# A change to a kernel

A Trainium2 kernel in raw Bass for eight cores. Each change is traced through the code before it is run; then its result is given, and at the end why.

## The inputs

From the reference program:

~~~python
kernel_name = 'mk_recurrent_d1_jaxref_1024_746985'
def setup_inputs(seed: int = 0):
    np.random.seed(seed)
    _w = jnp.asarray
    def _L0_attn_setup():
        import jax, jax.numpy as jnp
        import numpy as np
        N, B, C = (288, 64, 1024)
        H = 16
        P_PER_TASK = 4
        NUM_TASKS = 7
        def _prompt_mask(n, p, num_tasks, dtype):
            P = (num_tasks + 1) * p
            r = jnp.arange(n)[:, None]
            c = jnp.arange(n)[None, :]
            blocked = (c < P) & ~((r < P) & (r >= c // p * p))
            return jnp.where(blocked, -jnp.inf, 0.0).astype(dtype)
        key = jax.random.key(seed)
        k1, k2, k3 = jax.random.split(key, 3)
        x = jax.random.normal(k1, (N, B, C), dtype=jnp.float32)
        Wqkv = jax.random.normal(k2, (3 * C, C), dtype=jnp.float32) * 0.02
        bqkv = jnp.zeros((3 * C,), dtype=jnp.float32)
        Wproj = jax.random.normal(k3, (C, C), dtype=jnp.float32) * 0.02
        bproj = jnp.zeros((C,), dtype=jnp.float32)
        return {'x': x, 'Wqkv': Wqkv, 'bqkv': bqkv, 'Wproj': Wproj, 'bproj': bproj}
    _L0_attn_in = _L0_attn_setup()
    def _L0_ffn_setup():
        import jax, jax.numpy as jnp
        import numpy as np
        B, S, D_IN, D_OUT, N_COMP = (4, 2048, 1024, 1024, 8)
        key = jax.random.key(seed)
        kx, ksw, kcw = jax.random.split(key, 3)
        sel_lim = (6.0 / (D_IN + D_OUT * N_COMP)) ** 0.5
        comp_lim = (6.0 / (D_OUT + D_IN)) ** 0.5
        return {'x': jax.random.normal(kx, (B, S, D_IN), dtype=jnp.float32), 'sel_w': jax.random.uniform(ksw, (D_OUT * N_COMP, D_IN), minval=-sel_lim, maxval=sel_lim, dtype=jnp.float32), 'sel_b': jnp.zeros((D_OUT * N_COMP,), dtype=jnp.float32), 'comp_w': jax.random.uniform(kcw, (N_COMP, D_OUT, D_IN), minval=-comp_lim, maxval=comp_lim, dtype=jnp.float32), 'comp_b': jnp.zeros((N_COMP, D_OUT), dtype=jnp.float32)}
    _L0_ffn_in = _L0_ffn_setup()
    _d = {
        "L0_attn_x": _L0_attn_in["x"],
        "L0_attn_Wqkv": _L0_attn_in["Wqkv"],
        "L0_attn_bqkv": _L0_attn_in["bqkv"],
        "L0_attn_Wproj": _L0_attn_in["Wproj"],
        "L0_attn_bproj": _L0_attn_in["bproj"],
        "L0_ffn_sel_w": _L0_ffn_in["sel_w"],
        "L0_ffn_sel_b": _L0_ffn_in["sel_b"],
        "L0_ffn_comp_w": _L0_ffn_in["comp_w"],
        "L0_ffn_comp_b": _L0_ffn_in["comp_b"],
    }
    _x0 = _d["L0_attn_x"]
    _d["L0_attn_x"] = jax.random.normal(jax.random.fold_in(jax.random.key(seed), 1), (4, 4096, 1024), dtype=_x0.dtype)
    del _x0
    return _d
~~~

## The kernel

This version passes the check below.

~~~python
import numpy as np
from contextlib import ExitStack
import concourse.bass as bass
import concourse.mybir as mybir
from concourse.bass_utils import run_bass_kernel_spmd
F32 = mybir.dt.float32
BF16 = mybir.dt.bfloat16
U16 = mybir.dt.uint16
AF = mybir.ActivationFunctionType
ALU = mybir.AluOpType
AX = mybir.AxisListType
NCORES = 8
NSEQ = 4
IBC = 512
NT = 16
CM = 1024
KC = 8
NC = 8
HD = 64
SCALE = float(HD) ** -0.5
NCOMP = 8
NXT = 7
NRING = 8
NQKV = 96
NH = 128
NPIECE = 24 + 2 * 64 + 8
def half_of(h):
    return h // 16, (h // 2) % 8, h % 2
def cmp_steps(h):
    oc, w, half = half_of(h)
    return oc * 14 + (w - 1) * 2 + half + 1
def av_unit(h):
    j = (h - 6) // 3
    return j if h >= 6 and h % 3 == 0 and j < 32 else None
def proj_after(h):
    if h == NH - 1:
        return [5, 6, 7]
    return [(h - 107) // 4] if h >= 107 and (h - 107) % 4 == 0 else []
def group_order():
    groups = []
    for h in range(NH):
        groups += [("s", h), ("c", h)]
        for oc in proj_after(h):
            groups += [("p", 2 * oc), ("p", 2 * oc + 1)]
    return groups
def piece_order():
    pieces = [("q", i) for i in range(24)]
    for kind, at in group_order():
        if at % 2 == 0:
            pieces.append((kind, at // 2))
    return pieces
GROUPS = group_order()
PIECES = piece_order()
GROUP_AT = {g: i for i, g in enumerate(GROUPS)}
PIECE_AT = {g: i for i, g in enumerate(PIECES)}
def gate_at(h):
    g = h - 18
    if g < 0 or g % 16 > 1:
        return None
    return g // 16, g % 16
def qkv_unit(c, comp, tb):
    if c < 2:
        return tb * 6 + c * 3 + comp
    return 24 + (c - 2) * 12 + comp * 4 + tb
def build_program():
    nc = bass.Bass("TRN2", target_bir_lowering=False)
    x_h = nc.dram_tensor("x", [NSEQ, IBC, CM], F32, kind="ExternalInput").ap()
    w_h = nc.dram_tensor("w", [NPIECE, 128, 1024], F32, kind="ExternalInput").ap()
    xf_h = nc.dram_tensor("xf", [NC, 128, 2048], F32, kind="ExternalInput").ap()
    bt_h = nc.dram_tensor("btab", [128, 160], F32, kind="ExternalInput").ap()
    aw_h = nc.dram_tensor("awgt", [2, 2, 16, NSEQ, IBC], BF16, kind="Internal").ap()
    out_h = nc.dram_tensor("out", [NC, 128, 2048], F32, kind="ExternalOutput").ap()
    es0 = ExitStack()
    es_q = ExitStack()
    es_g = ExitStack()
    es_x = ExitStack()
    es_r = ExitStack()
    def sb(es, name, shape, dt):
        return es.enter_context(nc.sbuf_tensor(name, shape, dt))
    xnT = sb(es0, "xnT", [128, KC, 2048], BF16)
    ring = sb(es0, "ring", [128, NRING, KC, 128], BF16)
    Mx = sb(es0, "Mx", [128, 2, 1024], F32)
    Cb = sb(es0, "Cb", [128, 2, 1024], BF16)
    mask = sb(es0, "mask", [128, 2, 1024], U16)
    Aw = sb(es0, "Aw", [128, 1024], BF16)
    smd = sb(es0, "smd", [128, 1024], F32)
    smm = sb(es0, "smm", [128, 256], F32)
    smz = sb(es0, "smz", [128, 256], F32)
    smr = sb(es0, "smr", [128, 256], F32)
    abuf = sb(es0, "abuf", [128, 2, 2048], BF16)
    P2 = sb(es0, "P2", [128, 2048], BF16)
    T1 = sb(es0, "T1", [128, 1024], F32)
    ident = sb(es0, "ident", [128, 128], BF16)
    Zr = sb(es0, "Zr", [128, 62], BF16)
    bt = sb(es0, "bt", [128, 160], F32)
    eps_t = sb(es0, "eps_t", [128, 1], F32)
    bn6 = sb(es0, "bn6", [128, 2, 12], F32)
    mv = sb(es0, "mv", [128, NT, 2], F32)
    std = sb(es0, "std", [128, NT], F32)
    rstd = sb(es0, "rstd", [128, NT], F32)
    nmr = sb(es0, "nmr", [128, NT], F32)
    vA = sb(es0, "vA", [128, NC + 1, 2048], BF16)
    vT = vA[:, 1:NC + 1, :]
    attnT = vA[:, 0:NC, :]
    qk = sb(es_q, "qk", [128, 3, 2, 2048], BF16)
    prod = sb(es_q, "prod", [128, 2, 2048], BF16)
    es_q.close()
    Fg = sb(es_g, "Fg", [128, NC, 2, 1024], BF16)
    xt = sb(es_x, "xt", [128, NXT, CM], F32)
    xnb = sb(es_x, "xnb", [128, 2, CM], BF16)
    es_x.close()
    xre = sb(es_r, "xre", [128, 8, 1024], F32)
    es_r.close()
    es_g.close()
    outs = abuf[:].rearrange("p a f -> p (a f)").bitcast(F32).rearrange("p (a f) -> p a f", a=2)
    psum = [es0.enter_context(nc.psum_tensor(f"slot{i}", [128, 1024], F32)) for i in range(3)]
    aux = es0.enter_context(nc.psum_tensor("aux", [128, 1024], F32))
    def qkv_bank(u):
        return psum[(u % 6) // 2][:, (u % 2) * 512:(u % 2) * 512 + 512]
    def slot(kind, at):
        return psum[GROUP_AT[kind, at] % 3]
    def aux_bank(i):
        return aux[:, (i % 2) * 512:(i % 2) * 512 + 512]
    def sem(name):
        return es0.enter_context(nc.semaphore(name))
    const_ok = sem("const_ok")
    aw_out = sem("aw_out")
    ab_in = [sem("ab_in0"), sem("ab_in1")]
    bt_in = sem("bt_in")
    x_in = [sem(f"x_in{i}") for i in range(NXT)]
    stat_ok = sem("stat_ok")
    var_ok = sem("var_ok")
    std_ok = sem("std_ok")
    rsq_ok = sem("rsq_ok")
    rs_ok = sem("rs_ok")
    xn_ok = sem("xn_ok")
    tr_pe = sem("tr_pe")
    tr_out = sem("tr_out")
    w_in = [sem(f"w_in{i}") for i in range(NRING)]
    qkv_pe = sem("qkv_pe")
    qkv_out = sem("qkv_out")
    prod_ok = sem("prod_ok")
    sc_pe = sem("sc_pe")
    sm_step = sem("sm_step")
    dif_ok = sem("dif_ok")
    exp_ok = sem("exp_ok")
    a_ok = sem("a_ok")
    s_pe = sem("s_pe")
    c_pe = sem("c_pe")
    s0_out = sem("s0_out")
    c_out = sem("c_out")
    mask_ok = sem("mask_ok")
    max_ok = sem("max_ok")
    cp_ok = sem("cp_ok")
    p2_ok = sem("p2_ok")
    t1_ok = sem("t1_ok")
    av_ok = sem("av_ok")
    xr_in = [sem(f"xr_in{i}") for i in range(8)]
    fg_ok = sem("fg_ok")
    proj_pe = sem("proj_pe")
    gate_ok = sem("gate_ok")
    out_ok = sem("out_ok")
    o_done = [sem("o_done0"), sem("o_done1")]
    def rows_of(t):
        return t // 4, slice((t % 4) * 128, (t % 4) * 128 + 128)
    def sync_program(e):
        for t in range(NT):
            nn, rows = rows_of(t)
            if t >= NXT:
                e.wait_ge(xn_ok, t - NXT + 1)
            e.dma_start(out=xt[:, t % NXT, :], in_=x_h[nn, rows, :]).then_inc(x_in[t % NXT], 16)
            if t == 3:
                e.dma_start(out=bt[:], in_=bt_h).then_inc(bt_in, 16)
        e.wait_ge(tr_pe, NT)
        for p in range(8):
            load_rows(e, p)
        e.wait_ge(a_ok, 1)
        for bq in range(4):
            for n2 in range(2):
                e.dma_start(out=aw_h[n2, :, :, :, bq * 128:bq * 128 + 128].rearrange("a h m b -> (a h) m b"),
                            in_=Aw[bq * 32:bq * 32 + 32, n2 * 512:n2 * 512 + 512].rearrange("p (m b) -> p m b", m=NSEQ)
                            ).then_inc(aw_out, 16)
        e.wait_ge(aw_out, 128)
        for j in range(32):
            c, n = j // 4, j % 4
            if j >= 2:
                e.wait_ge(p2_ok, j - 1)
            for hh in range(2):
                e.dma_start(out=abuf[hh * 64:hh * 64 + 64, j % 2, :],
                            in_=aw_h[n // 2, n % 2, 2 * c + hh].rearrange("m b -> (m b)").unsqueeze(0).broadcast_to(
                                (64, 2048))).then_inc(ab_in[j % 2], 16)
        for p in range(14):
            store_rows(e, p)
            if p < 8:
                load_rows(e, p + 8)
        store_rows(e, 14)
        store_rows(e, 15)
        e.wait_ge(o_done[0], 16 * 8)
        e.wait_ge(o_done[1], 16 * 8)
    def load_rows(e, p):
        e.dma_start(out=xre[:, p % 8, :],
                    in_=xf_h[p // 2, :, (p % 2) * 1024:(p % 2) * 1024 + 1024]).then_inc(xr_in[p % 8], 16)
    def store_rows(e, p):
        e.wait_ge(out_ok, p + 1)
        e.dma_start(out=out_h[p // 2, :, (p % 2) * 1024:(p % 2) * 1024 + 1024],
                    in_=outs[:, p % 2, :]).then_inc(o_done[p % 2], 16)
    def tensor_program(e):
        def weight(i):
            return ring[:, i % NRING]
        def weight_wait(i):
            e.wait_ge(w_in[i % NRING], 16 * (i // NRING + 1))
        def tile_transposes(t):
            e.wait_ge(xn_ok, t + 1)
            if t >= 2:
                e.wait_ge(tr_out, t - 1)
            bank = aux_bank(t).bitcast(BF16)
            for k in range(KC):
                tr = e.transpose(bank[:, k * 128:(k + 1) * 128], xnb[:, t % 2, k * 128:(k + 1) * 128], ident[:])
            tr.then_inc(tr_pe, 1)
        def qkv_matmuls(c, comp, tb):
            u, i = qkv_unit(c, comp, tb), c * 3 + comp
            if u >= 6:
                e.wait_ge(qkv_out, u - 5)
            for k in range(KC):
                mm = e.matmul(qkv_bank(u), weight(i)[:, k, :], xnT[:, k, tb * 512:(tb + 1) * 512],
                              start=(k == 0), stop=(k == KC - 1))
            mm.then_inc(qkv_pe, 1)
        def score_matmuls(j):
            c, n = j // 4, j % 4
            e.wait_ge(prod_ok, j + 1)
            pj = prod[:, j % 2, :].rearrange("p (m b) -> p m b", m=NSEQ)
            row = (n % 2) * 16 + 2 * c
            for bq in range(4):
                mm = e.matmul(aux[bq * 32:bq * 32 + 32, (n // 2) * 512:(n // 2) * 512 + 512],
                              Zr[:, 30 - row:62 - row], pj[:, :, bq * 128:bq * 128 + 128],
                              start=(c == 0 and n % 2 == 0), stop=(c == NC - 1 and n % 2 == 1))
            mm.then_inc(sc_pe, 1)
        def slot_wait(kind, at):
            g = GROUP_AT[kind, at] - 3
            if g < 0:
                return
            kind, at = GROUPS[g]
            if kind == "c":
                e.wait_ge(c_out, at + 1)
            elif kind == "p":
                e.wait_ge(gate_ok, at + 1)
            elif half_of(at)[1] == 0:
                e.wait_ge(s0_out, half_of(at)[0] * 2 + at % 2 + 1)
            else:
                e.wait_ge(max_ok, cmp_steps(at))
        def half_matmuls(kind, at, rows):
            i = PIECE_AT[kind, at // 2]
            if at % 2 == 0:
                weight_wait(i)
            slot_wait(kind, at)
            ps = slot(kind, at)
            for q in range(2):
                tok = (at % 2) * 1024 + q * 512
                for k in range(KC):
                    mm = e.matmul(ps[:, q * 512:(q + 1) * 512], weight(i)[:, k, :], rows[:, k, tok:tok + 512],
                                  start=(k == 0), stop=(k == KC - 1))
            return mm
        e.wait_ge(const_ok, 6)
        for t in range(4):
            tile_transposes(t)
        for tb in range(4):
            e.wait_ge(tr_out, 4 * tb + 4)
            for i in range(6):
                if tb == 0:
                    weight_wait(i)
                qkv_matmuls(i // 3, i % 3, tb)
                if tb < 3 and i in (1, 2, 4, 5):
                    tile_transposes(4 * tb + 4 + (1, 2, 4, 5).index(i))
        for c in range(2, NC):
            for comp in range(3):
                weight_wait(c * 3 + comp)
                for tb in range(4):
                    qkv_matmuls(c, comp, tb)
                    at = comp * 4 + tb
                    if c == 2 and at % 3 == 2:
                        score_matmuls(2 * (at // 3))
                        score_matmuls(2 * (at // 3) + 1)
                    elif at % 3 == 2:
                        score_matmuls((c - 1) * 4 + at // 3)
        e.wait_ge(qkv_out, NQKV)
        for h in range(NH):
            half_matmuls("s", h, xnT).then_inc(s_pe, 1)
            if h == 0:
                score_matmuls(28)
                score_matmuls(29)
            half_matmuls("c", h, xnT).then_inc(c_pe, 1)
            if h == 0:
                score_matmuls(30)
                score_matmuls(31)
            for oc in proj_after(h):
                if oc == 0:
                    e.wait_ge(av_ok, 32)
                for half in range(2):
                    half_matmuls("p", 2 * oc + half, attnT).then_inc(proj_pe, 1)
    def scalar_program(e):
        def square_root(t):
            e.wait_ge(var_ok, t + 1)
            e.activation(std[:, t:t + 1], mv[:, t, 1:2], AF.Sqrt, bias=eps_t[:]).then_inc(std_ok, 1)
        def normalize(t):
            e.wait_ge(rs_ok, t + 1)
            if t >= 2:
                e.wait_ge(tr_pe, t - 1)
            e.activation(xnb[:, t % 2, :], xt[:, t % NXT, :], AF.Identity, scale=rstd[:, t:t + 1],
                         bias=nmr[:, t:t + 1]).then_inc(xn_ok, 1)
        def qkv_evict(c, comp, tb):
            u = qkv_unit(c, comp, tb)
            e.wait_ge(qkv_pe, u + 1)
            if comp < 2 and c >= 3:
                e.wait_ge(prod_ok, (c - 2) * 4)
            dst = vT[:, c, tb * 512:(tb + 1) * 512] if comp == 2 else qk[:, c % 3, comp, tb * 512:(tb + 1) * 512]
            e.activation(dst, qkv_bank(u), AF.Identity, bias=bt[:, c * 3 + comp:c * 3 + comp + 1]).then_inc(qkv_out, 1)
        def ffn_evict(h):
            oc, w, half = half_of(h)
            if w == 0:
                e.wait_ge(s_pe, h + 1)
                if oc:
                    e.wait_ge(max_ok, cmp_steps(h - 2))
                col = 24 + oc * 8
                e.activation(Mx[:, half, :], slot("s", h)[:], AF.Identity,
                             bias=bt[:, col:col + 1]).then_inc(s0_out, 1)
                dst = Fg[:, oc, half, :]
            else:
                if cmp_steps(h) > 2:
                    e.wait_ge(cp_ok, cmp_steps(h) - 2)
                dst = Cb[:, cmp_steps(h) % 2, :]
            e.wait_ge(c_pe, h + 1)
            col = 88 + oc * 8 + w
            e.activation(dst, slot("c", h)[:], AF.Identity, bias=bt[:, col:col + 1]).then_inc(c_out, 1)
        def gate(oc, half):
            e.wait_ge(cp_ok, oc * 14 + 12 + half + 1)
            e.activation(Fg[:, oc, half, :], Fg[:, oc, half, :], AF.Silu).then_inc(fg_ok, 1)
        e.wait_ge(const_ok, 6)
        square_root(0)
        for t in range(4):
            square_root(t + 1)
            normalize(t)
        e.wait_ge(bt_in, 16)
        for tb in range(4):
            for i in range(6):
                if tb < 3 and i in (0, 1, 3, 4):
                    t = 4 * tb + 4 + (0, 1, 3, 4).index(i)
                    if t + 1 < NT:
                        square_root(t + 1)
                    normalize(t)
                qkv_evict(i // 3, i % 3, tb)
        for c in range(2, NC):
            for comp in range(3):
                for tb in range(4):
                    qkv_evict(c, comp, tb)
        for h in range(NH):
            ffn_evict(h)
            if h == 1:
                e.wait_ge(dif_ok, 1)
                e.activation(smd[:], smd[:], AF.Exp, scale=SCALE).then_inc(exp_ok, 1)
            if gate_at(h):
                gate(*gate_at(h))
        gate(7, 0)
        gate(7, 1)
    def vector_program(e):
        def statistics(t):
            b = bn6[:, t % 2, :]
            e.wait_ge(x_in[t % NXT], 16 * (t // NXT + 1))
            if t >= 2:
                e.wait_ge(var_ok, t - 1)
            e.bn_stats(b[:, 0:6], xt[:, t % NXT, 0:512]).then_inc(stat_ok, 1)
            e.bn_stats(b[:, 6:12], xt[:, t % NXT, 512:1024]).then_inc(stat_ok, 1)
            e.wait_ge(stat_ok, 2 * t + 2)
            e.bn_aggr(mv[:, t, :], b).then_inc(var_ok, 1)
        def inverse_root(t):
            e.wait_ge(std_ok, t + 1)
            e.reciprocal(rstd[:, t:t + 1], std[:, t:t + 1]).then_inc(rsq_ok, 1)
            e.wait_ge(rsq_ok, t + 1)
            e.scalar_tensor_tensor(out=nmr[:, t:t + 1], in0=mv[:, t, 0:1], scalar=-1.0, in1=rstd[:, t:t + 1],
                                   op0=ALU.mult, op1=ALU.mult).then_inc(rs_ok, 1)
        def tile_evict(t):
            e.wait_ge(tr_pe, t + 1)
            e.tensor_copy(out=xnT[:, :, t * 128:(t + 1) * 128],
                          in_=aux_bank(t).bitcast(BF16).rearrange("p (k b) -> p k b", k=KC)).then_inc(tr_out, 1)
        def products(j):
            c, n = j // 4, j % 4
            e.wait_ge(qkv_out, qkv_unit(c, 1, 3) + 1)
            if j >= 2:
                e.wait_ge(sc_pe, j - 1)
            q_n = qk[:, c % 3, 0, n * 512:(n + 1) * 512].unsqueeze(1).broadcast_to((128, NSEQ, 512))
            e.tensor_tensor(out=prod[:, j % 2, :].rearrange("p (m b) -> p m b", m=NSEQ),
                            in0=qk[:, c % 3, 1, :].rearrange("p (m b) -> p m b", m=NSEQ),
                            in1=q_n, op=ALU.mult).then_inc(prod_ok, 1)
        def by_m(tile):
            return tile[:].rearrange("p (a m b) -> p a m b", a=2, m=NSEQ)
        def by_b(tile):
            return tile[:].rearrange("p (a m b) -> p a b m", a=2, m=NSEQ)
        def over_m(tile):
            return tile[:].rearrange("p (a b) -> p a b", a=2).unsqueeze(2).broadcast_to((128, 2, NSEQ, 128))
        def softmax_head():
            e.wait_ge(sc_pe, 32)
            e.tensor_reduce(out=smm[:], in_=by_b(aux), axis=AX.X, op=ALU.max).then_inc(sm_step, 1)
            e.wait_ge(sm_step, 1)
            e.tensor_tensor(out=by_m(smd), in0=by_m(aux), in1=over_m(smm), op=ALU.subtract).then_inc(dif_ok, 1)
        def softmax_tail():
            e.wait_ge(exp_ok, 1)
            e.tensor_reduce(out=smz[:], in_=by_b(smd), axis=AX.X, op=ALU.add).then_inc(sm_step, 1)
            e.wait_ge(sm_step, 2)
            e.reciprocal(smr[:], smz[:]).then_inc(sm_step, 1)
            e.wait_ge(sm_step, 3)
            e.tensor_tensor(out=by_m(Aw), in0=by_m(smd), in1=over_m(smr), op=ALU.mult).then_inc(a_ok, 1)
        def compare(h):
            oc, w, half = half_of(h)
            n = cmp_steps(h)
            ps = slot("s", h)
            col = 24 + oc * 8 + w
            e.wait_ge(s_pe, h + 1)
            if w == 1:
                e.wait_ge(s0_out, oc * 2 + half + 1)
            else:
                e.wait_ge(max_ok, n - 2)
            if n > 2:
                e.wait_ge(cp_ok, n - 2)
            e.scalar_tensor_tensor(out=mask[:, n % 2, :], in0=ps[:], scalar=bt[:, col:col + 1], in1=Mx[:, half, :],
                                   op0=ALU.add, op1=ALU.is_gt).then_inc(mask_ok, 1)
            e.wait_ge(mask_ok, n)
            e.scalar_tensor_tensor(out=Mx[:, half, :], in0=ps[:], scalar=bt[:, col:col + 1], in1=Mx[:, half, :],
                                   op0=ALU.add, op1=ALU.max).then_inc(max_ok, 1)
        def choose(h):
            oc, w, half = half_of(h)
            n = cmp_steps(h)
            e.wait_ge(c_out, h + 1)
            e.wait_ge(mask_ok, n)
            if n > 2:
                e.wait_ge(cp_ok, n - 2)
            e.copy_predicated(out=Fg[:, oc, half, :], mask=mask[:, n % 2, :],
                              data=Cb[:, n % 2, :]).then_inc(cp_ok, 1)
        def weigh_values(j):
            c, n = j // 4, j % 4
            e.wait_ge(ab_in[j % 2], 32 * (j // 2 + 1))
            if j:
                e.wait_ge(t1_ok, j)
            e.tensor_tensor(out=P2[:], in0=abuf[:, j % 2, :], in1=vT[:, c, :], op=ALU.mult).then_inc(p2_ok, 1)
            e.wait_ge(p2_ok, j + 1)
            if j:
                e.wait_ge(av_ok, j)
            e.tensor_tensor(out=T1[:], in0=P2[:, 0:1024], in1=P2[:, 1024:2048], op=ALU.add).then_inc(t1_ok, 1)
            e.wait_ge(t1_ok, j + 1)
            e.tensor_tensor(out=attnT[:, c, n * 512:(n + 1) * 512], in0=T1[:, 0:512], in1=T1[:, 512:1024],
                            op=ALU.add).then_inc(av_ok, 1)
        def epilogue(p):
            oc, half = p // 2, p % 2
            if p >= 2:
                e.wait_ge(o_done[p % 2], 16 * (p // 2))
            e.wait_ge(proj_pe, p + 1)
            e.wait_ge(fg_ok, p + 1)
            e.scalar_tensor_tensor(out=outs[:, p % 2, :], in0=slot("p", p)[:], scalar=bt[:, 152 + oc:153 + oc],
                                   in1=Fg[:, oc, half, :], op0=ALU.add, op1=ALU.mult).then_inc(gate_ok, 1)
            e.wait_ge(gate_ok, p + 1)
            e.wait_ge(xr_in[p % 8], 16 * (p // 8 + 1))
            e.tensor_tensor(out=outs[:, p % 2, :], in0=outs[:, p % 2, :], in1=xre[:, p % 8, :],
                            op=ALU.add).then_inc(out_ok, 1)
        for step in range(NT + 3):
            if step < NT:
                statistics(step)
            if 1 <= step <= NT:
                inverse_root(step - 1)
            if step >= 3:
                tile_evict(step - 3)
        e.wait_ge(bt_in, 16)
        for j in range(32):
            products(j)
        softmax_head()
        softmax_tail()
        for h in range(NH):
            oc, w, half = half_of(h)
            if w:
                compare(h)
            if av_unit(h) is not None:
                weigh_values(av_unit(h))
            if w:
                choose(h)
            for oc in proj_after(h):
                epilogue(2 * oc)
                epilogue(2 * oc + 1)
    def gpsimd_program(e):
        e.memset(eps_t[:], 1e-5).then_inc(const_ok, 1)
        e.memset(ident[:], 0.0).then_inc(const_ok, 1)
        e.memset(Zr[:], 0.0).then_inc(const_ok, 1)
        e.wait_ge(const_ok, 3)
        e.affine_select(out=ident[:], in_=ident[:], compare_op=ALU.not_equal, fill=1.0, base=0,
                        pattern=[[-1, 128]], channel_multiplier=1).then_inc(const_ok, 1)
        e.wait_ge(const_ok, 4)
        e.memset(Zr[0:64, 30:31], 1.0).then_inc(const_ok, 1)
        e.wait_ge(const_ok, 5)
        e.memset(Zr[64:128, 31:32], 1.0).then_inc(const_ok, 1)
        e.wait_ge(x_in[2], 16)
        for i in range(NPIECE):
            if i >= NRING:
                j = i - NRING
                if j < 24:
                    e.wait_ge(qkv_pe, qkv_unit(j // 3, j % 3, 3) + 1)
                else:
                    kind, at = PIECES[j]
                    e.wait_ge({"s": s_pe, "c": c_pe, "p": proj_pe}[kind], 2 * at + 2)
            e.dma_start(out=ring[:, i % NRING].rearrange("p k o -> p (k o)"),
                        in_=w_h[i]).then_inc(w_in[i % NRING], 16)
    with nc.Block() as block:
        block.sync(sync_program)
        block.tensor(tensor_program)
        block.scalar(scalar_program)
        block.vector(vector_program)
        block.gpsimd(gpsimd_program)
    es0.close()
    return nc
def _prep_inputs(L0_attn_x, L0_attn_Wqkv, L0_attn_bqkv, L0_attn_Wproj,
                 L0_attn_bproj, L0_ffn_sel_w, L0_ffn_sel_b, L0_ffn_comp_w,
                 L0_ffn_comp_b):
    f32 = np.float32
    def stationary(rows):
        return rows.T.reshape(KC, 128, 128).transpose(1, 0, 2).reshape(128, 1024)
    wqkv = np.asarray(L0_attn_Wqkv, dtype=f32).reshape(3, NC, 128, CM)
    sel = np.asarray(L0_ffn_sel_w, dtype=f32).reshape(NC, 128, NCOMP, CM)
    cmp_ = np.asarray(L0_ffn_comp_w, dtype=f32).reshape(NCOMP, NC, 128, CM)
    wproj = np.asarray(L0_attn_Wproj, dtype=f32).reshape(NC, 128, CM)
    w = []
    for kind, at in PIECES:
        if kind == "q":
            w.append(stationary(wqkv[at % 3, at // 3]))
        elif kind == "s":
            w.append(stationary(sel[at // 8, :, at % 8]))
        elif kind == "c":
            w.append(stationary(cmp_[at % 8, at // 8]))
        else:
            w.append(stationary(wproj[at]))
    w = np.ascontiguousarray(np.stack(w))
    bqkv = np.asarray(L0_attn_bqkv, dtype=f32).reshape(3, NC, 128).transpose(2, 1, 0).reshape(128, 24)
    bsel = np.asarray(L0_ffn_sel_b, dtype=f32).reshape(NC, 128, NCOMP).transpose(1, 0, 2).reshape(128, 64)
    bcmp = np.asarray(L0_ffn_comp_b, dtype=f32).reshape(NCOMP, NC, 128).transpose(2, 1, 0).reshape(128, 64)
    bproj = np.asarray(L0_attn_bproj, dtype=f32).reshape(NC, 128).T
    bt = np.ascontiguousarray(np.concatenate([bqkv, bsel, bcmp, bproj], axis=1))
    x = np.asarray(L0_attn_x, dtype=f32)
    in_maps = []
    for c in range(NCORES):
        xc = np.ascontiguousarray(x[:, c * IBC:(c + 1) * IBC, :])
        xf = np.ascontiguousarray(xc.reshape(NSEQ * IBC, CM).T.reshape(NC, 128, NSEQ * IBC))
        in_maps.append(dict(x=xc, xf=xf, w=w, btab=bt))
    return in_maps
def tokens_first(o):
    return np.ascontiguousarray(np.asarray(o).reshape(CM, NSEQ, IBC).transpose(1, 2, 0))
def kernel(**inputs):
    in_maps = _prep_inputs(**inputs)
    nc = build_program()
    res = run_bass_kernel_spmd(nc, in_maps, core_ids=list(range(NCORES)))
    return np.concatenate([tokens_first(r["out"]) for r in res.results], axis=1)
~~~

## The check

Each version is built for the chip and then run in the instruction-level simulator with its race detector on. The run must end, and the outputs must be finite and agree with the reference within bounds. A version can fail by a data race, a semaphore race, a deadlock, NaN or inf, wrong values, a read of memory that it has not written, or a refusal by the build. The simulator fills memory that was never written with NaN and refuses most reads of bytes that still belong to an earlier tile.

## Change 1, to the kernel above

~~~diff
--- before.py
+++ after.py
@@ -103,7 +103,7 @@
     vT = vA[:, 1:NC + 1, :]
     attnT = vA[:, 0:NC, :]
     qk = sb(es_q, "qk", [128, 3, 2, 2048], BF16)
-    prod = sb(es_q, "prod", [128, 2, 2048], BF16)
+    prod = sb(es_q, "prod", [128, 4, 2048], BF16)
     es_q.close()
     Fg = sb(es_g, "Fg", [128, NC, 2, 1024], BF16)
     xt = sb(es_x, "xt", [128, NXT, CM], F32)
@@ -228,13 +228,16 @@
         def score_matmuls(j):
             c, n = j // 4, j % 4
             e.wait_ge(prod_ok, j + 1)
-            pj = prod[:, j % 2, :].rearrange("p (m b) -> p m b", m=NSEQ)
+            pj = prod[:, j % 4, :].rearrange("p (m b) -> p m b", m=NSEQ)
             row = (n % 2) * 16 + 2 * c
             for bq in range(4):
                 mm = e.matmul(aux[bq * 32:bq * 32 + 32, (n // 2) * 512:(n // 2) * 512 + 512],
                               Zr[:, 30 - row:62 - row], pj[:, :, bq * 128:bq * 128 + 128],
                               start=(c == 0 and n % 2 == 0), stop=(c == NC - 1 and n % 2 == 1))
             mm.then_inc(sc_pe, 1)
+        def chunk_scores(c):
+            for n in range(NSEQ):
+                score_matmuls(4 * c + n)
         def slot_wait(kind, at):
             g = GROUP_AT[kind, at] - 3
             if g < 0:
@@ -276,22 +279,16 @@
                 weight_wait(c * 3 + comp)
                 for tb in range(4):
                     qkv_matmuls(c, comp, tb)
-                    at = comp * 4 + tb
-                    if c == 2 and at % 3 == 2:
-                        score_matmuls(2 * (at // 3))
-                        score_matmuls(2 * (at // 3) + 1)
-                    elif at % 3 == 2:
-                        score_matmuls((c - 1) * 4 + at // 3)
+                    if (c, comp, tb) == (2, 0, 1):
+                        chunk_scores(0)
+                    if (comp, tb) == (1, 2):
+                        chunk_scores(c - 1)
         e.wait_ge(qkv_out, NQKV)
         for h in range(NH):
             half_matmuls("s", h, xnT).then_inc(s_pe, 1)
             if h == 0:
-                score_matmuls(28)
-                score_matmuls(29)
+                chunk_scores(NC - 1)
             half_matmuls("c", h, xnT).then_inc(c_pe, 1)
-            if h == 0:
-                score_matmuls(30)
-                score_matmuls(31)
             for oc in proj_after(h):
                 if oc == 0:
                     e.wait_ge(av_ok, 32)
@@ -323,6 +320,9 @@
                 col = 24 + oc * 8
                 e.activation(Mx[:, half, :], slot("s", h)[:], AF.Identity,
                              bias=bt[:, col:col + 1]).then_inc(s0_out, 1)
+                if h == 1:
+                    e.wait_ge(dif_ok, 1)
+                    e.activation(smd[:], smd[:], AF.Exp, scale=SCALE).then_inc(exp_ok, 1)
                 dst = Fg[:, oc, half, :]
             else:
                 if cmp_steps(h) > 2:
@@ -354,9 +354,6 @@
                     qkv_evict(c, comp, tb)
         for h in range(NH):
             ffn_evict(h)
-            if h == 1:
-                e.wait_ge(dif_ok, 1)
-                e.activation(smd[:], smd[:], AF.Exp, scale=SCALE).then_inc(exp_ok, 1)
             if gate_at(h):
                 gate(*gate_at(h))
         gate(7, 0)
@@ -384,10 +381,10 @@
         def products(j):
             c, n = j // 4, j % 4
             e.wait_ge(qkv_out, qkv_unit(c, 1, 3) + 1)
-            if j >= 2:
-                e.wait_ge(sc_pe, j - 1)
+            if j >= 4:
+                e.wait_ge(sc_pe, j - 3)
             q_n = qk[:, c % 3, 0, n * 512:(n + 1) * 512].unsqueeze(1).broadcast_to((128, NSEQ, 512))
-            e.tensor_tensor(out=prod[:, j % 2, :].rearrange("p (m b) -> p m b", m=NSEQ),
+            e.tensor_tensor(out=prod[:, j % 4, :].rearrange("p (m b) -> p m b", m=NSEQ),
                             in0=qk[:, c % 3, 1, :].rearrange("p (m b) -> p m b", m=NSEQ),
                             in1=q_n, op=ALU.mult).then_inc(prod_ok, 1)
         def by_m(tile):
~~~

### Trace

1. The diff in order.
 - `prod` goes from `[128, 2, 2048]` to `[128, 4, 2048]` BF16, on `es_q`.
 - `score_matmuls` reads `prod[:, j % 4, :]`.
 - New helper `chunk_scores(c)` issues four score units.
 - In the qkv loop, scores are issued as whole chunks: chunk 0 at (2,0,1), chunk c-1 at (comp 1, tb 2). At h = 0, units 28 to 31 all come between `s` and `c`.
 - The Exp on `smd` moves inside `ffn_evict(1)`, between the `s0_out` and `c_out` activations.
 - `products` waits `sc_pe >= j - 3` from j = 4 and writes `prod[:, j % 4, :]`.

2. Score order and deadlock. chunk_scores(0) needs `prod_ok` 4. products(0..3) wait only for `qkv_out >= qkv_unit(0, 1, 3) + 1` = 3*6+1+1 = 20, with no `sc_pe` wait. By then the PE has issued through unit 25, so the evictions can reach 20. Chunk 1 at (2,1,2): products(4..7) wait for `qkv_out` 23 and `sc_pe` 1..4, which chunk 0 gives. Middle trip c = 5: chunk 4 needs `prod_ok` 20; products(16..19) wait for `sc_pe` 13..16, from chunk 3 at (4,1,2), and for the evictions of c = 4, comp 1, already fed by the PE.

3. Can the scalar queue block this? `qkv_evict` at c = 5 waits `prod_ok >= 12`, meaning products of chunk 2. These need `sc_pe` up to 8, from chunk 1 at (2,1,2), long issued. At c = 7 it waits for 20, needing `sc_pe` 16, from (4,1,2). Last trip: chunk 7 at h = 0 needs `sc_pe` 25..28, from chunk 6 at (7,1,2). No cycle.

4. Slot reuse inside `prod`. products(j) overwrites the slot of j-4, and its `e.wait_ge(sc_pe, j - 3)` demands that unit j-4 has completed. That closes reuse between the two engines.

5. The moved Exp. It waits `dif_ok` 1, which needs `sc_pe` 32. The PE issues units 28 to 31 after `s` 0 and before `c` 0; the slot waits up to there use only the drained qkv slots. `dif_ok` therefore does not depend on `c_out` 2 or on anything the scalar queue issues after the Exp. softmax_tail waits for `exp_ok` and needs nothing later. The count of `exp_ok` stays one. No deadlock here, and `smd` is ordered by `dif_ok` and `exp_ok`.

6. Aux banks: the transposes also use aux. The last tile_evict precedes products on the vector queue, and the PE's `e.wait_ge(tr_out, 4 * tb + 4)` at tb = 3 demands 16 before any score matmul. The first score into each aux half carries `start`: units 0 and 2, c = 0 with n = 0 and n = 2. Order within each bank is unchanged, so the has_written behaviour is too.

7. Where do the two new `prod` slots lie? Question: `es_q` is closed and its bytes are given to later tensors. Let base be the start of `qk`. `qk` takes 3*2*2048*2 = 24576 bytes per partition. Old `prod` took 2*2048*2 = 8192, ending at base+32768. `Fg` takes 8*2*1024*2 = 32768, so it starts at base and ended exactly where old `prod` ended. New `prod` takes 16384 and ends at base+40960. `prod[:, 2]` is base+32768..36864 and `prod[:, 3]` is base+36864..40960.

8. Tensors after `Fg`: `xt` starts at base+32768 with slots of 4096 bytes, so `prod[:, 2]` lies on xt slot 0 and `prod[:, 3]` on xt slot 1. After `es_x.close()`, `xre` also starts at base+32768, with eight slots of 1024*4 = 4096 bytes. So `prod[:, 2]` is exactly `xre[:, 0, :]` and `prod[:, 3]` is `xre[:, 1, :]`. Space is no matter: the peak of this region stays at 65536 bytes.

9. Against `xt`: the last users of slots 0 and 1 are normalize(14) and normalize(15). products(2) waits for `qkv_out` 20, an eviction in tb = 3, whose matmuls follow the transposes of tiles 14 and 15, which wait `xn_ok` 15 and 16. statistics reads sit earlier, covered by the chain through `var_ok`. That overlap is ordered.

10. Against `xre`: the sync program does `e.wait_ge(tr_pe, NT)` and then `load_rows(e, p)` for p = 0..7. It writes `xre[:, 0, :]` and `xre[:, 1, :]` by DMA with increments on `xr_in[0]` and `xr_in[1]`. The only waits on `xr_in` are in `epilogue`: `e.wait_ge(xr_in[p % 8], 16 * (p // 8 + 1))`, near h = 107 onward.

11. products(2) writes `prod[:, 2, :]` after `qkv_out` 20, with no `sc_pe` wait since j < 4. It has no wait on `xr_in[0]`, and the DMA has no wait on `prod_ok` or `sc_pe`. `tr_pe` 16 comes at the end of tb = 2, after which the DMA starts; products(2) comes in tb = 3 or just after. So two writers, the DMA queue and the vector engine, touch the same bytes with no order either way. score_matmuls(2) reading `prod[:, 2]` on the PE is equally unordered with that DMA. Products 3 has the same fault with `xre[:, 1, :]`.

12. Consequence for values: products 6, 10, ..., 30 keep writing `xre[:, 0]` after the load, and loads for p = 8 come only after store 0. epilogue(0) and epilogue(1) would add bf16 product bits read as fp32 instead of the residual. So the output is also damaged for p = 0 and 1, and the scores of units 2 and 3 may be too. These show later than the race.

13. `Fg` against `prod`: oc 6 and 7 lie on `prod[:, 0]` and `prod[:, 1]`, written long after `sc_pe` 32. The first `Fg` write, for h = 0, waits `c_pe` 1, and the `c` matmuls now follow all 32 score units on the PE, so `prod_ok` 32 stands behind it. Ordered.

14. Weighing. The reordered scores, the semaphore counts and the moved Exp hold. The enlarged `prod` runs 8192 bytes past the `Fg` footprint into `xre` slots 0 and 1, whose loads are ordered with nothing on the products side. The unordered pair exists on every schedule and is met early, in the qkv phase; the wrong residual rows come only at the end. The forecast is a data race between the `xre` load DMAs and the `prod` writes.

Verdict before the run: it fails with a data race (chance of passing: 3 in 100).

### Result

The version failed with a data race.

~~~text
RaceCondition: Single-core race (core 0)
WRITE(prod) without proper synchronization with prior op WRITE(xre) that updates xr_in0 to 16, but this WRITE only waited on xr_in0 >= 0. The prior op is SDMA packets on HWDGE queue of SP (qSPDynamicHW) engines 0,1,2,3,4,5,6,7,8,9,10,11,12,13,14,15 (#17 on engine 0).
Prior Instruction I-73 :  SP DMACopy out=[dt.float32@xre_set:[[8192, 128], [1, 1024]]] in=[dt.float32@xf_set:[[2048, 128], [1, 1024]]] queue=qSPDynamicHW mode=Copy oob_is_err=True cce_op=AluOpType.bypass single_packet=False ant_dge_precooked=True  update:S[xr_in0]+=16
Current Instruction I-7151 : DVE TensorTensor out=[dt.bfloat16@prod_set+4096:[[8192, 128], [1, 2048]]] in=[dt.bfloat16@qk_set+2048:[[12288, 128], [1, 2048]], dt.bfloat16@qk_set+1024:[[12288, 128], [0, 4], [1, 512]]] op=AluOpType.mult  update:S[prod_ok]++1
~~~

## Trying a fix

Step 11 of the trace found this pair: the message's prior I-73 writes `xre[:, 0, :]` and updates `xr_in0` to 16, and I-7151 writes `prod_set+4096`, slot 2. Slots 2 and 3 need every score unit finished before `load_rows` 0 and 1; `sc_pe` 32 supplies that.

~~~diff
--- before.py
+++ after.py
@@ -173,5 +173,8 @@
                 e.dma_start(out=bt[:], in_=bt_h).then_inc(bt_in, 16)
         e.wait_ge(tr_pe, NT)
-        for p in range(8):
+        for p in range(2, 8):
+            load_rows(e, p)
+        e.wait_ge(sc_pe, 32)
+        for p in range(2):
             load_rows(e, p)
         e.wait_ge(a_ok, 1)
~~~

`sc_pe` 32 stands behind all product writes and score reads, so both loads follow them. Slots 2 to 7 of `xre` start at base+40960, past `prod`. Each slot keeps its own `xr_in` count. The sync queue already waits for `a_ok`, which needs `sc_pe` 32, and nothing before that wants a later sync DMA, so no cycle arises. A fault hidden by the early stop is the remaining risk; the reordered scores and moved Exp recount cleanly. Chance of passing: 93 in 100.

The patched version passed the check.

The pass confirms that order before `load_rows` 0 and 1 suffices in the simulator; the patched version was not run on a chip. The patch cures the fault and keeps all four slots. Strictly, slot 2 needs only `sc_pe` 31, since unit 30 is its last reader. It gives up the overlap of those two loads with the qkv phase. Allocating `prod` on `es0` is another place to mend.

## Why change 1 failed

The rule is that of shared bytes: a load may enter them only after the old buffer's last use. By the Trainium skill's DMA page, a load's data is known to have landed only at its full completion count. Before the change, `prod` ended where `Fg` ends, so `tr_pe` 16 protected these loads. A chip would be harmed (not run): `epilogue(0)` could add product bits, and a late load spoil scores.

The trace in hindsight. The forecast before the run was right. Steps 7, 8, 10 and 11 decided it and hold. Recounted: `qkv_out` 20 for chunk 0 and 23 for chunk 1, and the `prod_ok` and `sc_pe` trips of steps 2 and 3. The patched version keeps the regrouped scores and the moved Exp, and its pass bears out steps 2, 3 and 5. The message does not name the twin overlap of `prod[:, 3]` with `xre[:, 1]`; the same wait orders it. No run shows the residual damage of step 12.

To carry over. When a buffer in a closed allocation scope grows, add up its new end against each tensor that reuses those bytes, and look for a wait that orders every early DMA load into them with the old buffer's users.
